# A change to a kernel

A Trainium2 kernel in raw Bass. Each change is traced through the code before it is run; then its result is given, and at the end why.

## The inputs

From the reference program:

~~~python
kernel_name = 'mk_conv_attn_hybrid_d2_conv_nhwc256_r4_748602'
~~~

The reference program's inputs, by name, type and shape:

~~~text
x: float32 [8, 16, 16, 64]
L0_conv_om_kernel: float32 [3, 3, 64, 27]
L0_conv_om_bias: float32 [27]
L0_conv_kernel: float32 [576, 64]
L0_conv_bias: float32 [1, 1, 1, 64]
L1_attn_ln_gamma: float32 [64]
L1_attn_ln_beta: float32 [64]
L1_attn_f_in_proj_w: float32 [256, 64]
L1_attn_f_conv_w: float32 [128, 1, 4]
L1_attn_f_conv_b: float32 [128]
L1_attn_f_x_proj_w: float32 [48, 128]
L1_attn_f_dt_proj_w: float32 [128, 16]
L1_attn_f_dt_proj_b: float32 [128]
L1_attn_f_A_log: float32 [128, 16]
L1_attn_f_D: float32 [128]
L1_attn_f_out_proj_w: float32 [64, 128]
L1_attn_b_in_proj_w: float32 [256, 64]
L1_attn_b_conv_w: float32 [128, 1, 4]
L1_attn_b_conv_b: float32 [128]
L1_attn_b_x_proj_w: float32 [48, 128]
L1_attn_b_dt_proj_w: float32 [128, 16]
L1_attn_b_dt_proj_b: float32 [128]
L1_attn_b_A_log: float32 [128, 16]
L1_attn_b_D: float32 [128]
L1_attn_b_out_proj_w: float32 [64, 128]
L1_ffn_W_gat: float32 [64, 16]
L1_ffn_att_src: float32 [4, 4]
L1_ffn_att_dst: float32 [4, 4]
L1_ffn_b_gat: float32 [16]
L1_ffn_ln_gamma: float32 [16]
L1_ffn_ln_beta: float32 [16]
L1_ffn_W1: float32 [4, 64, 128]
L1_ffn_b1: float32 [4, 128]
L1_ffn_W2: float32 [4, 128, 64]
L1_ffn_b2: float32 [4, 64]
L1_ffn_edge_index: int32 [2, 262144]
~~~

## The kernel

This version passes the check below. Parts that the changes do not touch are left out, as marked.

~~~python
from contextlib import ExitStack
import concourse.bass as bass
from concourse import mybir
P = 128
BATCH, HEIGHT, WIDTH, C = 8, 16, 16, 64
SEQ = HEIGHT * WIDTH
T = BATCH * SEQ
NT = T // P
K2 = 9
OM = 3 * K2
OMW = 32
DI, DS, DTR, TAPS = 128, 16, 16, 4
SEQP = SEQ + 2 * (TAPS - 1)
HALF = T // 2
EDGES = 262144
EPP = EDGES // P
LAST = T - 1
HI, LO = 32, 64
HALVED, QUARTER, TOP = EPP // 2, EPP // 4, 16
LIST = QUARTER + 2 * TOP
LIST_AT = HALVED + QUARTER
KEYS = LIST_AT + LIST
HCH = LIST // 2
CHUNKS = [(e, HCH) for e in range(0, LIST, HCH)]
SRC_BITS = 14
OWNER0 = P // 2
KEY0 = 1 << 24
NO_KEY = -float(1 << 26)
CAP = 56
W = 56
ROUNDS = CAP // 8
OMQ = 4
TPQ = NT // OMQ
DVE_TAPS, POOL_TILES = [5, 4], 2
NPO = T // P
W_AT = (0, 16, 32, 46, W)
PE_HEADS = 2
WCH = len(W_AT) - 1
COUNT_AT, BASE_AT, TABLE_AT = (4, 7), 9, 13
HATS_AT = (2, 5, 8)
WC_MAX = max(b - a for a, b in zip(W_AT, W_AT[1:]))
POOL_NODES = 5
EARLY, MIDDLE = 2, 4
HIDDEN_AFTER = ((4, 5), (6, 7), (), ())
SUMS_AFTER = (5, 6)
HEADS, EXP = 4, 4
HE = HEADS * EXP
ROW = HE + HEADS
FOLD = C + ROW
JB = 6
J_BANK = ((0, 6, 2), (6, 12, 3), (12, 16, 0))
WMAMBA = 2 * 8 * 16
HID = 2 * C
LW = 32
BIG = 1.0e30
GROUP = 4
SLOTS = GROUP + 1
XK_STREAM, LN_STREAM, COPY_STREAM, Z_STREAM, STATS_STREAM = (24, 20), 26, 10, 12, 14
LEFT_COLUMN = 9 + (P // LW) * 33
LEFT_ROUND = 4 + 8 * LEFT_COLUMN
# ... lines 61 to 63 left out
ALU = mybir.AluOpType
ACT = mybir.ActivationFunctionType
AX = mybir.AxisListType.X
class Link:
    def __init__(self, eng, sem):
        self.eng, self.sem, self.n = eng, sem, 0
    def __call__(self, ins):
        self.go(ins)
        self.wait()
    def go(self, ins):
        self.n += 1
        ins.then_inc(self.sem, 1)
    def wait(self):
        self.eng.wait_ge(self.sem, self.n)
def program(nc, a, out):
    with ExitStack() as ctx:
        def sb(name, shape, dt=F32):
            return ctx.enter_context(nc.sbuf_tensor(name, shape, dt))
        def sem(name):
            return ctx.enter_context(nc.semaphore(name))
        ps = ctx.enter_context(nc.psum_tensor("ps", [P, 8, 512], F32))
        def banks(lo, n, parts=P):
            return ps[0:parts, lo:lo + n, :].rearrange("p b n -> p (b n)")
        class Arena:
            def __init__(self, name, words):
                self.mem, self.words, self.top = sb(name, [P, words]), words, 0
            def __call__(self, n, dt=F32, parts=P):
                lo, words = self.top, n if dt != BF16 else (n + 1) // 2
                self.top += words
                assert self.top <= self.words, self.top
                v = self.mem[0:parts, lo:lo + words]
                return v if dt == F32 else v.bitcast(dt)
# ... lines 96 to 98 left out
        ph = sb("ph", [P, 1])
        pl = sb("pl", [P, 1])
# ... lines 101 to 104 left out
        iota_n = sb("iota_n", [P, P], BF16)
# ... lines 106 to 138 left out
        om = sb("om", [P, NT, OM])
        msk = sb("msk", [P, NT, K2])
# ... lines 141 to 150 left out
        run = sb("run", [P, CAP])
        slot = sb("slot", [P, CAP])
        dig = sb("dig", [P, 2, CAP])
        base_b = sb("base_b", [P, P], BF16)
        ell = sb("ell", [P, 2, W])
# ... lines 156 to 168 left out
        amax = sb("amax", [P, HEADS, NPO])
        mx = sb("mx", [P, HEADS, NPO])
        mcur = sb("mcur", [P, HEADS, NPO])
        den = sb("den", [P, HEADS, NPO])
        acc = sb("acc", [P, HEADS, EXP, NPO])
        g1 = sb("g1", [P, HEADS, NPO])
        g2 = sb("g2", [P, HEADS, NPO])
        g4 = sb("g4", [P, HEADS, EXP, NPO])
        agg = sb("agg", [P, NPO, HE])
        un = acc[:].rearrange("p h x j -> p (h x j)").rearrange("p (t c) -> p t c", t=TPQ)
        hr_words = hrow[:].rearrange("p j r -> p (j r)")
        fold = hr_words[:, 0:2 * FOLD]
        cent = hr_words[0:C, 2 * FOLD:2 * FOLD + 2 * C]
        att_blk = hr_words[0:HE, 2 * FOLD + 2 * C:2 * FOLD + 2 * C + HEADS]
        o_wt = [g4[:].rearrange("p h x j -> p (h x j)")[0:C, DI * d:DI * d + DI] for d in range(2)]
        at_words = atmp[:].rearrange("p j n -> p (j n)")
        st16 = at_words[:, 0:6 * NPO].rearrange("p (j s) -> p j s", s=6)
        mv16 = at_words[:, 6 * NPO:8 * NPO].rearrange("p (j s) -> p j s", s=2)
        gs = sb("gs", [P, 6, NPO])
        sc = sb("sc", [P, NPO, EXP])
        gate = sb("gate", [P, NPO, EXP])
        pause = sb("pause", [P, 4])
        left_row = sb("left_row", [P, ROW + 1])
        left_idx = sb("left_idx", [P, 2], I32)
        m8 = sb("m8", [P, 8])
        ar = Arena("arena", 26800)
        one_hi = ar(HI * HCH, BF16).rearrange("p (v e) -> p v e", v=HI)
        one_lo = ar(LO * HCH, BF16).rearrange("p (v e) -> p v e", v=LO)
        s_buf = [ar(K2 * SEQ).rearrange("p (k y x) -> p k y x", k=K2, x=WIDTH)]
        s_t = [ar(2 * K2 * P).rearrange("p (n q) -> p n q", n=2 * K2) for _ in range(2)]
        xk = [ar(2 * K2 * C).rearrange("p (t n) -> p t n", t=2) for _ in range(2)]
        wy = ar(NT * K2 * HEIGHT).rearrange("p (t k y) -> p t k y", t=NT, k=K2)
        wy_end = ar.top
        ar.top = 0
        src_i = ar(EPP, I32)
        dst_i = ar(EPP, I32)
        e_off = ar(EPP)
# ... lines 206 to 210 left out
        third, fourth = ar(QUARTER), ar(QUARTER)
        code, code_src, code_lo, code_hi = (ar(LIST, I32) for _ in range(4))
        counted = ar(LIST)
        ar.top = 0
        own1 = ar(CAP * P, BF16).rearrange("p (c q) -> p c q", c=CAP)
        look = ar(CAP * P, BF16).rearrange("p (c q) -> p c q", c=CAP)
        pay = ar(CAP * 2 * W, BF16).rearrange("p (c h w) -> p c h w", c=CAP, h=2)
        slot1 = ar(CAP * W, BF16).rearrange("p (c w) -> p c w", c=CAP)
        key_tmp = ar(KEYS + CAP, BF16)
        assert ar.top <= (HI + LO) * HCH // 2
        ar.top = wy_end
        cw_b = [ar(TAPS * DI).rearrange("p (k c) -> p k c", k=TAPS) for _ in range(2)]
        om_t = s_t[1].rearrange("p n q -> p (n q)")[:, 0:TPQ * P]
        ar.top = 0
        xnt = ar(BATCH * SEQP).rearrange("p (b s) -> p b s", b=BATCH)
        x0_at = ar.top
        xs, zs, dtv, uu = ([ar(T)] for _ in range(4))
        bc3 = [ar(T, BF16) for _ in range(2)]
        wg_t = xs[0][0:HE, 0:2 * C]
        loop_at = ar.top
        da = [ar(HALF) for _ in range(2)]
        hh = [ar(HALF) for _ in range(2)]
        gg = [ar(HALF) for _ in range(2)]
        x1_at = ar.top
        for x in (xs, zs, dtv, uu):
            x.append(ar(T))
        ar.top = loop_at
        sp_ln = [ar(T)]
        sp_c = [ar(T)]
        r1 = [ar(T, parts=64)]
        ar.top = 0
        vt = ar(T // 2)
        v_tok, d_tok = (ar(NT * C).rearrange("p (t c) -> p t c", t=NT) for _ in range(2))
        hid = [ar(HID * 8) for _ in range(2)]
        assert ar.top <= x0_at + 2 * T
        ar.top = x0_at + 2 * T
        a_e, b_e = (ar(HEADS * NPO * W).rearrange("p (h j w) -> p h j w", h=HEADS, j=NPO) for _ in range(2))
# ... lines 248 to 255 left out
        def chunk_products(wc):
            return prod[:, 0:HE * NPO * wc].rearrange("p (h x j w) -> p h x j w", h=HEADS, x=EXP, j=NPO)
        def chunk_sums(c):
            return ps[:, 2 + c % 2, 0:PE_HEADS * EXP * NPO]
        def chunk_rows(wc):
            return nb_t[:, 0:ROW * wc].rearrange("p (r w) -> p r w", r=ROW)
        def chunk_weights(wc):
            return e_c[:, 0:HEADS * NPO * wc].rearrange("p (h j w) -> p h j w", h=HEADS, j=NPO)
# ... lines 264 to 274 left out
        wx = br(NT * K2 * WIDTH).rearrange("p (t k x) -> p t k x", t=NT, k=K2)
# ... lines 276 to 300 left out
        res_d = nc.dram_tensor("res_scratch", [T, C], F32).ap()
        tab_d = nc.dram_tensor("node_rows", [T, ROW], F32).ap()
        cnt_d = nc.dram_tensor("hist_scratch", [4, T], F32).ap()
        left_d = nc.dram_tensor("left_scratch", [1, P * (ROW + 1)], F32).ap()
# ... lines 305 to 319 left out
        PRE = ("f_", "b_")
        edge_v = a["edges"].rearrange("r (p e) -> r p e", p=P)
        @block.sync
        def _(sp):
# ... lines 324 to 327 left out
            for r in range(2):
                sp.dma_start(w_om2[C * r:C * r + C, :, 0:OM], om_k[r]).then_inc(s["wconv_in"], 16)
            sp.dma_start(w_om1[:, :, 0:OM], om_k[2]).then_inc(s["wconv_in"], 16)
            sp.dma_start(b_om[:], a["om_bias"].to_broadcast([P, OM])).then_inc(s["wconv_in"], 16)
            sp.dma_start(w_cv[:], a["kernel"].rearrange("(k c) n -> c k n", c=C)).then_inc(s["wconv_in"], 16)
            sp.dma_start(b_cv[:], a["bias"].to_broadcast([P, C])).then_inc(s["wconv_in"], 16)
            sp.dma_start(src_i, edge_v[0]).then_inc(s["edge_in"], 16)
            sp.dma_start(dst_i, edge_v[1]).then_inc(s["edge_in"], 16)
# ... lines 336 to 385 left out
        def _(g):
# ... lines 387 to 390 left out
            g.sem_inc(s["ident_ready"], 1)
            g.memset(w_om2[:, :, OM:OMW], 0.0).then_inc(s["ompad_ready"], 1)
            g.memset(w_om1[:, :, OM:OMW], 0.0).then_inc(s["ompad_ready"], 1)
            k(g.memset(pairmat[:], 0.5))
            pv = pairmat[:].rearrange("p (g two) -> p g two", two=2)
# ... lines 396 to 425 left out
            def tap_weights(d):
                for r in range(2):
                    rr, tap = slice(C * r, C * r + C), (r if d == 0 else 1 - r)
                    g.tensor_tensor(w_tap[d][rr], in_w[d][rr, 0:DI].unsqueeze(1).to_broadcast([C, TAPS // 2, DI]), cw_b[d][rr, tap:TAPS:2, :],
                                    ALU.mult).then_inc(s["taps_ready"], 1)
                    g.wait_ge(s["taps_ready"], 2 * d + r + 1)
# ... lines 432 to 435 left out
            for i in range(POOL_TILES):
                kk, nk = slice(DVE_TAPS[i], K2), K2 - DVE_TAPS[i]
                g.tensor_tensor(s_buf[i % 2][:, kk], wy[:, i, kk].unsqueeze(3).to_broadcast([P, nk, HEIGHT, WIDTH]),
                                wx[:, i, kk].unsqueeze(2).to_broadcast([P, nk, HEIGHT, WIDTH]), ALU.mult).then_inc(s["s2_ready"], 1)
            g.wait_ge(s["const_ready"], 1)
            g.wait_ge(s["cw_in"], 96)
# ... lines 442 to 450 left out
            def uu_of(d):
                g.wait_ge(s["dt_ready"], d + 1)
                g.tensor_tensor(uu[d], dtv[d], xs[d], ALU.mult).then_inc(s["uu_ready"], 1)
                g.wait_ge(s["uu_ready"], d + 1)
            uu_of(0)
            g.wait_ge(s["bc_ready"], 2)
            def own_b(grp, blk):
                d, c0 = blk // 2, (blk % 2) * HALF
                g.wait_ge(s["c_ready"], grp * SLOTS + 2)
                g.tensor_tensor(bx, uu[d][:, c0:c0 + HALF], bx, ALU.mult).then_inc(s["bx_ready"], 1)
            def with_c(grp):
                for r in range(GROUP):
                    n = grp * GROUP + r
                    g.wait_ge(s["scan_ready"], n + 3)
                    g.wait_ge(s["c_ready"], grp * SLOTS + (r + 3))
                    g.wait_ge(s["g_used"], n + 1)
                    g.tensor_tensor(gg[r % 2], hh[r % 2], cs[r % 2], ALU.mult).then_inc(s["g_ready"], 1)
# ... lines 468 to 513 left out
        def _(pe):
# ... lines 515 to 538 left out
            def om_turn():
                pe.wait_ge(s["omt_ready"], 1)
                for i in range(TPQ):
                    m = pe.transpose(ps[:, 5, P * i:P * i + P], om_t[:, P * i:P * i + P], ident[:])
                m.then_inc(s["om_ready"], 1)
            def xk_part(n):
                b, tau, hf = n // 4, (n // 2) % 2, n % 2
                if n >= 1:
                    pe.wait_ge(s["xk_ready"], n)
                pe.matmul(ps[:, 7, 0:288], xc[:, b, P * tau:P * tau + P],
                          w_cv[:].rearrange("p k n -> p (k n)")[:, 288 * hf:288 * hf + 288], start=True, stop=True).then_inc(s["xk_psum"], 1)
# ... lines 550 to 563 left out
            def owners_before():
                pe.wait_ge(s["own_ready"], 1)
                pe.wait_ge(s["hist_ready"], 1)
                for c in range(CAP):
                    m = pe.matmul(ps[:, 4, P:2 * P], tri[:], own1[:, c, :], start=(c == 0), stop=(c == CAP - 1))
                m.then_inc(s["base_psum"], 1)
            def slot_table():
                pe.wait_ge(s["pay_ready"], 1)
                for c in range(CAP):
                    m = pe.matmul(ps[:, 4, 2 * P:2 * P + 2 * W], own1[:, c, :], pay[:, c, :, :].rearrange("p h w -> p (h w)"),
                                  start=(c == 0), stop=(c == CAP - 1))
                m.then_inc(s["ell_psum"], 1)
            def hist_chunk(ch):
                pe.wait_ge(s["onehot_ready"], ch + 1)
                for e in range(0, CHUNKS[ch][1], 4):
                    for q in range(4):
                        m = pe.matmul(ps[32 * q:32 * q + 32, 4, 0:LO], one_hi[:, :, e + q], one_lo[:, :, e + q],
                                      start=(ch == 0 and e == 0), stop=(ch == len(CHUNKS) - 1 and e == CHUNKS[ch][1] - 4),
                                      tile_position=(0, 32 * q))
                m.then_inc(s["onehot_used"], 1)
            def stream(n, bank, c0=0):
                for _ in range(n):
                    pe.matmul(ps[:, bank, c0:512], tri[:], iota_n[:, c0 // 4:].unsqueeze(1).to_broadcast([P, 4, P - c0 // 4]), start=True, stop=True)
# ... lines 587 to 593 left out
            for i in range(NT):
# ... lines 595 to 621 left out
                if i == NT - 2:
                    pe.wait_ge(s["fold_ready"], 3)
                    pe.matmul(ps[:, 7, 192 + HE:192 + ROW], wg_t, att_blk, start=True, stop=True).then_inc(s["fold_psum"], 1)
                if i < NT - 2:
                    xk_part(5 + 2 * i)
# ... lines 627 to 669 left out
            def project_z(d):
                for hf in range(2):
                    pe.wait_ge(s["xs_ready"], 2 * d + hf + 1)
                    for q in (2 * hf, 2 * hf + 1):
                        m = pe.matmul(ps[:, 4 * d + q, :], in_w[d][0:C, DI:2 * DI], xnt[0:C, 2 * q:2 * q + 2, TAPS - 1:TAPS - 1 + SEQ],
                                      start=True, stop=True)
                    m.then_inc(s["z_psum"], 1)
            def project_bc(d):
                for hf in range(2):
                    pe.wait_ge(s["z_ready"], 2 * d + hf + 1)
                    for q in (2 * hf, 2 * hf + 1):
                        m = pe.matmul(ps[0:96, 4 * d + q, :], xp_w[d][:], xs[d][:, 512 * q:512 * q + 512], start=True, stop=True)
                    m.then_inc(s["dbc_psum"], 1)
            def project_dt(d):
                for hf in range(2):
                    pe.wait_ge(s["rest_ready"], 2 * d + hf + 1)
                    for q in (2 * hf, 2 * hf + 1):
                        m = pe.matmul(ps[:, 4 * d + q, :], dt_w[d][:], xs[d][:, 512 * q:512 * q + 512], start=True, stop=True)
                    m.then_inc(s["dt_psum"], 1)
# ... lines 689 to 696 left out
            def rows(d, hf, i0, n, e):
                pe.wait_ge(s["scan_ready"], n + 1)
                for q in range(2):
                    m = pe.matmul(ps[:, 6 * e + q, :], sel[:, i0].to_broadcast([96, P]),
                                  bc3[d][0:96, hf * HALF + 512 * q:hf * HALF + 512 * q + 512], start=True, stop=True)
                m.then_inc(s["b_psum"], 1)
            def rows_c(d, hf, i0, slot):
                pe.wait_ge(s["c_ready"], slot + 1)
                for q in range(2):
                    m = pe.matmul(ps[:, 2 + q, :], sel[:, i0].to_broadcast([96, P]),
                                  bc3[d][0:96, hf * HALF + 512 * q:hf * HALF + 512 * q + 512], start=True, stop=True)
                m.then_inc(s["c_psum"], 1)
            def add_state(n, e):
                pe.wait_ge(s["g_ready"], n + 3)
                for q in range(2):
                    m = pe.matmul(ps[:, 4 + q, :], ident[:], gg[e][:, 512 * q:512 * q + 512], start=False, stop=True, skip_group_check=True)
                m.then_inc(s["g_used"], 1)
            def skip_path(blk):
                d, c0 = blk // 2, (blk % 2) * HALF
                for q in range(2):
                    pe.matmul(ps[:, 4 + q, :], diag_d[d][:], xs[d][:, c0 + 512 * q:c0 + 512 * q + 512], start=True, stop=True)
            def first_rows(blk):
                d, hf = blk // 2, blk % 2
                pe.wait_ge(s["bc_ready"], d + 1)
                rows_c(d, hf, slice(GROUP - 1, GROUP), 4 * blk * SLOTS)
                for e in range(2):
                    rows(d, hf, slice(e, e + 1), 16 * blk + e, e)
                    if e == 0 and blk == 0:
                        skip_path(0)
                    rows_c(d, hf, slice(DS + e, DS + e + 1), 4 * blk * SLOTS + 1 + e)
# ... lines 727 to 754 left out
            def token_out(grp, j):
                j0, j1, bank = J_BANK[grp]
                return ps[:, bank, FOLD * (j - j0):FOLD * (j - j0) + FOLD]
            def out_first(grp):
                j0, j1, bank = J_BANK[grp]
                for j in range(j0, j1, 2):
                    pe.matmul(ps[:, bank, FOLD * (j - j0):FOLD * (j - j0) + 2 * FOLD], res_t[:, j // 2, :], fold, start=(j == j0), stop=True,
                              skip_group_check=True)
                for j in range(j0, j1):
                    pe.matmul(token_out(grp, j), zs[0][:, j:T:NPO], o_w[0][:], start=False, stop=True, skip_group_check=True)
# ... lines 765 to 785 left out
            def expert_bias(h):
                if h:
                    pe.wait_ge(s["eo_read"], 2)
                for bank in (0, 1, 4, 5):
                    pe.matmul(ps[:, bank, :], sel[:, 0:1].to_broadcast([96, P]), b2_part.unsqueeze(1).to_broadcast([96, 2, EXP * C]),
                              start=True, stop=True)
            def expert_out(n):
                h, e = n // EXP, n % EXP
                if e == 0:
                    expert_bias(h)
                pe.wait_ge(s["hid_ready"], n + 1)
                for jl in range(8):
                    o = 256 * (jl % 2) + C * e
                    at = 512 * (jl % 2) + P * (jl // 2)
                    m = pe.matmul(ps[:, 4 * (jl // 4) + (jl % 4) // 2, o:o + C], hid[n % 2][:, at:at + P], w2[:, e, :],
                                  start=False, stop=True, skip_group_check=True)
                m.then_inc(s["eo_psum"], 1)
            def slot_sums(c):
                wc = W_AT[c + 1] - W_AT[c]
                slots = prod[:, 0:PE_HEADS * EXP * NPO * wc].rearrange("p (q w) -> p q w", w=wc)
                pe.wait_ge(s["prod_ready"], c + 1)
                for w in range(wc):
                    m = pe.matmul(chunk_sums(c), ident[:], slots[:, :, w], start=(w == 0), stop=(w == wc - 1))
                m.then_inc(s["sums_done"], 1)
# ... lines 810 to 812 left out
            for n in range(2 * EXP):
# ... lines 814 to 822 left out
                if n in SUMS_AFTER:
                    slot_sums(SUMS_AFTER.index(n))
            expert_out(2 * EXP - 1)
            for c in range(len(SUMS_AFTER), WCH):
                slot_sums(c)
        @block.scalar
        def _(act):
            f = act.activation
            k = Link(act, s["act_step"])
            act.wait_ge(s["var_ready"], 1)
            f(gnv[:, 1, :], gnv[:, 0, :], ACT.Sqrt).then_inc(s["std_ready"], 1)
            act.wait_ge(s["const_ready"], 1)
            act.wait_ge(s["gn_ready"], 1)
            for b in range(BATCH):
                f(xpad[C:P, b, 1:1 + HEIGHT, 0:WIDTH], ps[C:P, b // 2, (b % 2) * SEQ:(b % 2) * SEQ + SEQ].rearrange("p (y x) -> p y x", x=WIDTH),
                  ACT.Identity, scale=gnv[C:P, 1, b:b + 1], bias=gnv[C:P, 2, b:b + 1]).then_inc(s["xhat2_ready"], 1)
            act.wait_ge(s["xhat_ready"], BATCH)
            f(xc.rearrange("p b (y x) -> p b y x", x=WIDTH), xpad[0:C, :, 1:1 + HEIGHT, 1:1 + WIDTH], ACT.Copy).then_inc(s["xc_ready"], 1)
            f(pause[:, 3:4], ident[:, 0:1], ACT.Sigmoid)
            act.wait_ge(s["omt_psum"], 1)
            f(om_t, ps[:, 4, :], ACT.Copy).then_inc(s["omt_ready"], 1)
            def hats(q):
                ii = slice(TPQ * q, TPQ * q + TPQ)
                act.wait_ge(s["off_ready"], q + 1)
                f(wx[:, ii], wx[:, ii], ACT.Abs, bias=pl[:]).then_inc(s["abs_step"], 1)
                f(wy[:, ii], wy[:, ii], ACT.Abs, bias=ph[:]).then_inc(s["abs_step"], 1)
                act.wait_ge(s["abs_step"], 2 * q + 1)
                f(wx[:, ii], wx[:, ii], ACT.Relu, scale=-1.0, bias=1.0)
                act.wait_ge(s["abs_step"], 2 * q + 2)
                f(wy[:, ii], wy[:, ii], ACT.Relu, scale=-1.0, bias=1.0)
                f(msk[:, ii], om[:, ii, 2 * K2:OM], ACT.Sigmoid).then_inc(s["hat_ready"], 1)
            def xk_copy(n):
                b, tau, hf = n // 4, (n // 2) % 2, n % 2
                act.wait_ge(s["xk_psum"], n + 1)
                if b >= 2:
                    act.wait_ge(s["conv_out"], 2 * b - 2)
                f(xk[b % 2][:, tau, 288 * hf:288 * hf + 288], ps[:, 7, 0:288], ACT.Copy).then_inc(s["xk_ready"], 1)
            def ln_root(n):
                sl = slice(TPQ * (n // 2), TPQ * (n // 2) + TPQ)
                act.wait_ge(s["ln_var"], n + 1)
                f(lns[:, 4, sl], lns[:, 3, sl], ACT.Sqrt).then_inc(s["ln_std"], 1)
            for n in range(4):
                xk_copy(n)
                if n == 1:
                    hats(0)
            for i in range(NT):
                if i >= 2:
                    act.wait_ge(s["conv_out"], i - 1)
                for q in range(3):
                    n = 3 * i + q
                    act.wait_ge(s["st_psum"], n + 1)
                    f(s_t[i % 2][:, 6 * q:6 * q + 6, :].rearrange("p n q -> p (n q)"), banks(2 * (n % 2), 2)[:, 0:6 * P], ACT.Copy).then_inc(s["st_ready"], 1)
                    if q == 1 and i < NT - 2:
                        xk_copy(4 + 2 * i)
                if i in HATS_AT:
                    hats(HATS_AT.index(i) + 1)
                if i == NT - 2:
                    act.wait_ge(s["fold_psum"], 2)
                    f(wg_t, ps[0:HE, 7, 0:2 * C], ACT.Copy).then_inc(s["fold_ready"], 1)
                    for r in range(2):
                        rr, at = slice(C * r, C * r + C), FOLD * r + C
                        f(fold[rr, at:at + HE], ps[rr, 7, 192:192 + HE], ACT.Copy).then_inc(s["fold_ready"], 1)
                if i >= 6 and i % 2 == 0:
                    ln_root(i // 2 - 3)
                if i < NT - 2:
                    xk_copy(5 + 2 * i)
                if i == NT - 2:
                    act.wait_ge(s["fold_psum"], 3)
                    for r in range(2):
                        rr, at = slice(C * r, C * r + C), FOLD * r + C + HE
                        f(fold[rr, at:at + HEADS], ps[rr, 7, 192 + HE:192 + ROW], ACT.Copy).then_inc(s["fold_ready"], 1)
                elif i == NT - 1:
                    act.wait_ge(s["fold_psum"], 5)
                    for d in range(2):
# ... lines 897 to 899 left out
            act.wait_ge(s["s2_ready"], POOL_TILES)
            for part in range(2):
                sl = slice(0, NT - TPQ) if part == 0 else slice(NT - TPQ, NT)
                act.wait_ge(s["xn_ready"], 3 + part)
                f(xn2[:, sl, 0, :], x_tok[:, sl], ACT.Copy)
                f(xn2[:, sl, 1, :], x_tok[:, sl], ACT.Copy).then_inc(s["xn2_ready"], 1)
                if part == 0:
                    ln_root(6)
                    ln_root(7)
            act.wait_ge(s["gb_in"], 32)
            act.wait_ge(s["da_zero"], 1)
            for part in range(2):
                act.wait_ge(s["xnt_psum"], part + 1)
                bb = slice(0, 6) if part == 0 else slice(6, 8)
                for r in range(2):
                    rr = slice(C * r, C * r + C)
                    f(xnt[rr, bb, TAPS - 1 - r:TAPS - 1 - r + SEQ], ps[rr, 3 * part:3 + part, :].rearrange("p b n -> p (b n)").rearrange("p (b s) -> p b s", s=SEQ),
                      ACT.Identity, scale=gb[rr, 0:1], bias=gb[rr, 1:2]).then_inc(s["xnt_ready"], 1)
            for d in range(2):
                act.wait_ge(s["dtw_psum"], 2)
                f(dt_w[d][:], ps[:, 7, DI * d:DI * d + DI], ACT.Copy).then_inc(s["dtw_ready"], 1)
            cols = [slice(HALF * hf, HALF * hf + HALF) for hf in range(2)]
            def silu_z(d):
                for hf in range(2):
                    act.wait_ge(s["z_psum"], 2 * d + hf + 1)
                    f(zs[d][:, cols[hf]], banks(4 * d + 2 * hf, 2), ACT.Silu).then_inc(s["z_ready"], 1)
            for d in range(2):
                for hf in range(2):
                    act.wait_ge(s["xs_psum"], 2 * d + hf + 1)
                    f(xs[d][:, cols[hf]], banks(4 * d + 2 * hf, 2), ACT.Silu, bias=vec[d][:, 0:1]).then_inc(s["xs_ready"], 1)
            silu_z(0)
            silu_z(1)
# ... lines 932 to 935 left out
            for d in range(2):
                for hf in range(2):
                    act.wait_ge(s["dt_psum"], 2 * d + hf + 1)
                    if d == 0:
                        f(dtv[d][:, cols[hf]], banks(2 * hf, 2), ACT.Relu, bias=vec[d][:, 1:2]).then_inc(s["sp_relu"], 1)
                    f(uu[d][:, cols[hf]], banks(4 * d + 2 * hf, 2), ACT.Abs, bias=vec[d][:, 1:2]).then_inc(s["sp_abs"], 1)
                act.wait_ge(s["sp_abs"], 2 * d + 2)
                f(uu[d], uu[d], ACT.Exp, scale=-1.0).then_inc(s["sp_exp"], 1)
            act.wait_ge(s["wmamba_in"], WMAMBA)
            for d in range(2):
                f(neg_a[d][:], neg_a[d][:], ACT.Exp).then_inc(s["nega_ready"], 1)
            for d in range(2):
                act.wait_ge(s["sp_exp"], d + 1)
                f(sp_ln[d], uu[d], ACT.Ln, bias=1.0).then_inc(s["sp_ln"], 1)
            for d in range(2):
                act.wait_ge(s["nega_ready"], d + 1)
                f(neg_a[d][:], neg_a[d][:], ACT.Copy, scale=-1.0).then_inc(s["nega_ready"], 1)
            def b_copy(grp):
                act.wait_ge(s["c_psum"], grp * SLOTS + 1)
                f(bx, banks(2, 2), ACT.Copy).then_inc(s["c_ready"], 1)
            def states(grp, src, lo, d, column):
                for r in range(GROUP):
                    n, e = grp * GROUP + r, r % 2
                    act.wait_ge(s["scan_ready"], n + 1)
                    f(da[e].rearrange("p (b s) -> p b s", s=SEQ)[:, :, lo:lo + SEQ - 1], src, ACT.Exp,
                      scale=neg_a[d][:, column(r)]).then_inc(s["da_ready"], 1)
                    if r == 0:
                        b_copy(grp)
# ... lines 964 to 985 left out
            def hidden(n):
                h, e = n // EXP, n % EXP
                act.wait_ge(s["hid_psum"], n + 1)
                if n >= 2:
                    act.wait_ge(s["eo_psum"], n - 1)
                f(hid[n % 2], banks(6, 2), ACT.Gelu, bias=b1[:, e:e + 1]).then_inc(s["hid_ready"], 1)
                if e == 0 and h:
                    experts_read()
            def experts_read():
                act.wait_ge(s["eo_psum"], EXP)
                for hf in range(2):
                    j0 = 4 * hf
                    f(eo[:, j0:j0 + 4].rearrange("p j e c -> p (j e c)"), banks(4 * hf, 2), ACT.Copy).then_inc(s["eo_read"], 1)
# ... lines 999 to 1025 left out
        def _(v):
            k = Link(v, s["dve_step"])
            def bc(ap, axis, n):
                shape = list(ap.unsqueeze(axis).shape)
                shape[axis] = n
                return ap.unsqueeze(axis).to_broadcast(shape)
# ... lines 1032 to 1068 left out
            def fold_keys(upper, lower, src, n):
                k.go(tt(upper, src[:, 0:n], src[:, n:2 * n], ALU.max))
                k(tt(lower, src[:, 0:n], src[:, n:2 * n], ALU.min))
            def sift(upper, lower, to, step):
                def pairs(x):
                    return x.rearrange("p (a two b) -> p a two b", two=2, b=step)
                k(tt(pairs(to), pairs(upper), pairs(lower)[:, :, ::-1, :], ALU.min))
                k(tt(pairs(upper), pairs(upper), pairs(lower)[:, :, ::-1, :], ALU.max))
            def take_top(src, at):
                for r in range(TOP // 8):
                    o = listed[:, at + 8 * r:at + 8 * r + 8]
                    k(v.max(out=o, in_=src))
                    k(v.match_replace(out=src, in_to_replace=o, in_values=src, imm_value=NO_KEY))
            fold_keys(first, second, edge, HALVED)
            sift(first, second, keys[:, 0:HALVED], HALVED // 2)
            def read_om():
                v.wait_ge(s["om_ready"], 1)
                tt(om[:].rearrange("p (q i) n -> p i q n", q=OMQ), ps[:, 5, :].rearrange("p (i q n) -> p i q n", i=TPQ, q=OMQ)[:, :, :, 0:OM],
                   b_om[:].unsqueeze(1).unsqueeze(1).to_broadcast([P, TPQ, OMQ, OM]), ALU.add).then_inc(s["om_read"], 1)
            def offsets(q):
                ii = slice(TPQ * q, TPQ * q + TPQ)
                for i2 in range(2):
                    jj = slice(TPQ * q + i2, TPQ * q + TPQ, 2)
                    k.go(tt(wy[:, jj], bc(om[:, jj, 0:2 * K2:2], 3, HEIGHT),
                            bc(iota_y[:, i2, :].rearrange("p (k y) -> p k y", k=K2), 1, TPQ // 2), ALU.add))
                tt(wx[:, ii], bc(om[:, ii, 1:2 * K2:2], 3, WIDTH), bc(iota_x[:], 1, TPQ), ALU.add).then_inc(s["off_ready"], 1)
            def masks(q):
                ii = slice(TPQ * q, TPQ * q + TPQ)
                v.wait_ge(s["hat_ready"], q + 1)
                k(ts(msk[:, ii], msk[:, ii], 2.0, None, ALU.mult))
                tt(wx[:, ii], wx[:, ii], bc(msk[:, ii], 3, WIDTH), ALU.mult).then_inc(s["wx_ready"], 1)
            read_om()
            v.wait_ge(s["om_read"], 1)
            offsets(0)
            take_top(keys[:, 0:HALVED], QUARTER)
            def second_fold():
                upper = listed[:, 0:QUARTER]
                fold_keys(upper, third, first, QUARTER)
                sift(upper, third, fourth, QUARTER // 2)
                sift(upper, fourth, third, QUARTER // 4)
                sift(upper, third, keys[:, HALVED:LIST_AT], QUARTER // 8)
                take_top(keys[:, HALVED:LIST_AT], QUARTER + TOP)
            def digits():
                k(ts(code, listed, -1.0, None, ALU.mult))
                k.go(ts(code_src, code, (1 << SRC_BITS) - 1, None, ALU.bitwise_and))
                k.go(ts(code_lo, code, SRC_BITS - 1, 2 * (LO - 1), ALU.arith_shift_right, ALU.bitwise_and))
                k(ts(code_hi, code, SRC_BITS + 6, None, ALU.arith_shift_right))
                k.go(stt(out=lo_b[:], in0=code_src, scalar=float(LAST), in1=code_lo, op0=ALU.is_lt, op1=ALU.add))
                k.go(v.tensor_copy(hi_b[:], code_hi))
                k(ts(counted, code_src, LAST - 0.5, NO_KEY, ALU.is_gt, ALU.mult))
                k(tt(listed, listed, counted, ALU.add))
            def conv_sum(i):
                v.wait_ge(s["conv_out"], i + 1)
                tt(x_tok[:, i, :], x_tok[:, i, :], ps[:, 5 + i % 2, 0:C], ALU.add).then_inc(s["t1_ready"], 1)
# ... lines 1123 to 1136 left out
            def spread(g, src):
                half = slice(TPQ * (g % 2), TPQ * (g % 2) + TPQ)
                for j in range(TPQ):
                    k.go(v.bn_stats(out=st6[:, half, :][:, j, :], in_=src[:, j, :]))
                k.wait()
                for j in range(TPQ):
                    k.go(v.bn_aggr(out=mv[:, half, :][:, j, :], in_=st6[:, half, :][:, j, :]))
                k.wait()
                sl = slice(TPQ * g, TPQ * g + TPQ)
                ts(lns[:, 3, sl], mv[:, half, 1], 1e-5, None, ALU.add).then_inc(s["ln_var"], 1)
            def scaled(g, n, dst, src, done):
                sl = slice(TPQ * g, TPQ * g + TPQ)
                v.wait_ge(s["ln_std"], n)
                k(v.reciprocal(lns[:, 5, sl], lns[:, 4, sl]))
                for j in range(TPQ):
                    m = ts(dst[:, j, :], src[:, j, :], mv[:, TPQ * (g % 2) + j, 0:1], lns[:, 5, TPQ * g + j:TPQ * g + j + 1], ALU.subtract, ALU.mult)
                    if done is not None and j == TPQ - 1:
                        m.then_inc(done, 1)
                    else:
                        k.go(m)
                k.wait()
            def ln_first(g):
                v.wait_ge(s["t1_ready"], TPQ * g + TPQ)
                spread(g, x_tok[:, TPQ * g:TPQ * g + TPQ])
            def ln_second(g):
                sl = slice(TPQ * g, TPQ * g + TPQ)
                scaled(g, 2 * g + 1, un, x_tok[:, sl], None)
                tt(x_tok[:, sl], x_tok[:, sl], un, ALU.add).then_inc(s["res_ready"], 1)
                spread(g, un)
            def ln_end(g):
                v.wait_ge(s["res_out"], 16 * g + 16)
                scaled(g, 2 * g + 2, x_tok[:, TPQ * g:TPQ * g + TPQ], un, s["xn_ready"])
            def onehots(ch, part):
                e0, en = CHUNKS[ch]
                if part == 0 and ch:
# ... lines 1172 to 1181 left out
            def extract(r):
                k(v.max(out=comp[:, 8 * r:8 * r + 8], in_=listed))
                k(v.match_replace(out=listed, in_to_replace=comp[:, 8 * r:8 * r + 8], in_values=listed, imm_value=NO_KEY))
            def taps(i):
                if i >= 2:
                    v.wait_ge(s["st_psum"], 3 * i - 3)
                kk = slice(0, DVE_TAPS[i] if i < POOL_TILES else K2)
                tt(s_buf[i % 2][:, kk], bc(wy[:, i, kk], 3, WIDTH), bc(wx[:, i, kk], 2, HEIGHT), ALU.mult).then_inc(s["s_ready"], 1)
            def edge_digits():
                k(ts(key_i[:], comp, -1.0, None, ALU.mult))
# ... lines 1192 to 1194 left out
                k(ts(int_a[:, 0, :], key_i[:], 4, 127, ALU.arith_shift_right, ALU.bitwise_and))
                k(ts(dig[:, 0, :], int_a[:, 0, :], 1.0, None, ALU.add))
                k(ts(int_a[:, 1, :], key_i[:], SRC_BITS, 15, ALU.arith_shift_right, ALU.bitwise_and))
                k(ts(int_a[:, 2, :], key_i[:], 15, None, ALU.bitwise_and))
                k(stt(out=dig[:, 1, :], in0=int_a[:, 2, :], scalar=16.0, in1=int_a[:, 1, :], op0=ALU.mult, op1=ALU.add))
                k(v.memset(same[:, 0:1], 0.0))
                k(tt(same[:, 1:CAP], owner[:, 1:CAP], owner[:, 0:CAP - 1], ALU.is_equal))
                k(v.tensor_tensor_scan(run[:], same[:], same[:], 0.0, ALU.mult, ALU.add))
            def owner_rows():
                v.wait_ge(s["onehot_used"], len(CHUNKS))
                v.tensor_copy(hist_s[:], ps[:, 4, 0:LO]).then_inc(s["hist_ready"], 1)
                tt(own1, bc(iota_n[:], 1, CAP), bc(owner_b[:], 2, P), ALU.is_equal).then_inc(s["own_ready"], 1)
            def ranks():
                v.wait_ge(s["own_ready"], 1)
                v.wait_ge(s["base_psum"], 1)
                k(ts(base_b[:], ps[:, 4, P:2 * P], float(P), None, ALU.min))
                k(tt(look, own1, bc(base_b[:], 1, CAP), ALU.mult))
            def slots():
                for half in (P // 2, P // 4, P // 8):
                    k(tt(look[:, :, 0:half], look[:, :, 0:half], look[:, :, half:2 * half], ALU.add))
                k(v.tensor_reduce(out=slot[:], in_=look[:, :, 0:P // 8], axis=AX, op=ALU.add))
                v.sem_inc(s["look_read"], 1)
                k(tt(slot[:], slot[:], run[:], ALU.add))
            def payload():
                k(tt(slot1, bc(iota_n[:, 0:W], 1, CAP), bc(slot[:], 2, W), ALU.is_equal))
                k.go(tt(pay[:, :, 0, :], slot1, bc(dig[:, 0, :], 2, W), ALU.mult))
                tt(pay[:, :, 1, :], slot1, bc(dig[:, 1, :], 2, W), ALU.mult).then_inc(s["pay_ready"], 1)
            def left_over():
                k(ts(same[:], slot[:], W - 0.5, -2.0 * NO_KEY, ALU.subtract, ALU.mult))
                k(tt(comp, same[:], comp, ALU.min))
                ts(key_tmp, keys[:], 0.5 - KEY0, 0.0, ALU.is_gt, ALU.add, accum_out=nleft[:, 0:1]).then_inc(s["left_count"], 1)
            def slot_list():
                v.wait_ge(s["ell_psum"], 1)
                v.tensor_copy(ell[:].rearrange("p h w -> p (h w)"), ps[:, 4, 2 * P:2 * P + 2 * W]).then_inc(s["ell_read"], 1)
                v.wait_ge(s["ell_read"], 1)
                k(v.tensor_copy(ell_i[:, 0, :], ell[:, 1, :]))
                k(ts(ell_i[:, 1, :], ell_i[:, 0, :], 4, None, ALU.arith_shift_right))
                k(ts(ell_i[:, 2, :], ell_i[:, 0, :], 15, None, ALU.bitwise_and))
                k(ts(jslot[:, 1, :], ell[:, 0, :], 1.0, 0.0, ALU.subtract, ALU.max))
                k(ts(jslot[:, 0, :], ell[:, 0, :], 0.5, -100.0, ALU.is_lt, ALU.mult))
                k(tt(jslot[:, 0, :], jslot[:, 0, :], ell_i[:, 2, :], ALU.add))
                stt(out=src_idx[:], in0=jslot[:, 1, :], scalar=16.0, in1=ell_i[:, 1, :], op0=ALU.mult, op1=ALU.add).then_inc(s["idx_ready"], 1)
                k(tt(pen[:], bc(jslot[:, 0, :], 1, NPO), bc(iota_j[:], 2, W), ALU.is_equal))
                k(ts(pen[:], pen[:], 1.0, BIG, ALU.subtract, ALU.mult))
            def left_rounds():
                v.wait_ge(s["left_psum"], 1)
                k(v.reduce_max(nleft[0:1, 1:2], ps[0:1, 4, 3 * P:4 * P], AX))
                k(ts(nleft_i[0:1, 1:2], nleft[0:1, 1:2], 7.0, None, ALU.add))
                ts(nleft_i[0:1, 0:1], nleft_i[0:1, 1:2], 3, None, ALU.arith_shift_right).then_inc(s["left_known"], 1)
            def ahead(i):
                if i == 7:
                    edge_digits()
                elif i == 10:
                    owner_rows()
                elif i == 12:
                    ranks()
                if i % TPQ == 0:
                    masks(i // TPQ)
                    v.wait_ge(s["wx_ready"], i // TPQ + 1)
            def behind(i):
                if i == 2:
                    digits()
                    onehots(0, 0)
                elif i == 3:
                    offsets(1)
                    onehots(0, 1)
                    onehots(0, 2)
                elif i == 4:
                    onehots(0, 3)
                elif i == 5:
                    for r in range(4):
                        extract(r)
                elif i == 6:
                    for r in range(4, ROUNDS):
                        extract(r)
                    offsets(2)
                elif i == 7:
                    ln_first(0)
                    onehots(1, 0)
                elif i == 8:
                    for part in range(1, 4):
                        onehots(1, part)
                elif i == 9:
                    ln_second(0)
                    offsets(3)
                elif i == 10:
                    ln_end(0)
                elif i == 11:
                    ln_first(1)
                elif i == 12:
                    slots()
                elif i == 13:
                    ln_second(1)
                    payload()
                elif i == 14:
                    left_over()
                elif i == 15:
                    ln_end(1)
                    ln_first(2)
            masks(0)
            v.wait_ge(s["wx_ready"], 1)
            taps(0)
            taps(1)
            second_fold()
            v.wait_ge(s["xb_ready"], 1)
            for i in range(2, NT):
                ahead(i)
                taps(i)
                if i >= 4:
                    conv_sum(i - 4)
                behind(i)
            conv_sum(NT - 4)
            ln_second(2)
            conv_sum(NT - 3)
            slot_list()
            for r in range(2):
                rr = slice(C * r, C * r + C)
                k(v.memset(xnt[rr, :, 0:TAPS - 1 - r], 0.0))
                m = v.memset(xnt[rr, :, TAPS - 1 - r + SEQ:SEQP], 0.0)
                if r:
                    m.then_inc(s["da_zero"], 1)
                else:
                    k(m)
            conv_sum(NT - 2)
            ln_end(2)
            conv_sum(NT - 1)
            ln_first(3)
            ln_second(3)
            ln_end(3)
            left_rounds()
            def rests(d):
                for hf in range(2):
                    cols = slice(HALF * hf, HALF * hf + HALF)
                    v.wait_ge(s["hi_ready"], 2 * d + hf + 1)
                    tt(r1[d][:, cols], banks(4 * d + 2 * hf, 2, 64), bc3[d][0:64, cols], ALU.subtract).then_inc(s["rest_ready"], 1)
            def middles(d):
                v.wait_ge(s["rest_ready"], 2 * d + 2)
                v.tensor_copy(bc3[d][0:64, :], r1[d]).then_inc(s["mid_ready"], 1)
            def softplus_low(d):
                v.wait_ge(s["sp_exp"], d + 1)
                k(ts(sp_c[d], uu[d], 1.0, 1.0, ALU.add, ALU.subtract))
                k(tt(sp_c[d], uu[d], sp_c[d], ALU.subtract))
            def softplus_sum(d):
                v.wait_ge(s["sp_ln"], d + 1)
                k(tt(sp_c[d], sp_c[d], sp_ln[d], ALU.add))
                v.wait_ge(s["sp_relu"], 2 * d + 2)
                tt(dtv[d], dtv[d], sp_c[d], ALU.add).then_inc(s["dt_ready"], 1)
            def no_decay(d):
                first = 0 if d == 0 else SEQ - 1
                k(v.memset(da[0].rearrange("p (b s) -> p b s", s=SEQ)[:, :, first:first + 1], 0.0))
                v.memset(da[1].rearrange("p (b s) -> p b s", s=SEQ)[:, :, first:first + 1], 0.0).then_inc(s["da_zero"], 1)
# ... lines 1346 to 1378 left out
            def gated(blk):
                d, c0 = blk // 2, (blk % 2) * HALF
                v.wait_ge(s["g_used"], 16 * blk + 18)
                tt(zs[d][:, c0:c0 + HALF], zs[d][:, c0:c0 + HALF], banks(4, 2), ALU.mult).then_inc(s["yg_ready"], 1)
# ... lines 1383 to 1404 left out
            def tokens(grp):
                j0, j1, bank = J_BANK[grp]
                return ps[:, bank, 0:FOLD * (j1 - j0)].rearrange("p (j n) -> p j n", n=FOLD)
# ... lines 1408 to 1434 left out
            def lrelu(dst, src):
                return stt(out=dst, in0=src, scalar=0.2, in1=src, op0=ALU.mult, op1=ALU.max)
# ... lines 1437 to 1460 left out
            def flat(x):
                return x.rearrange("p h j w -> p (h j) w")
            ad2, mc2 = adst[:].rearrange("p h j -> p (h j)"), mcur[:].rearrange("p h j -> p (h j)")
            def left_edges(n, c, at):
                done = [0]
                def step(ins):
                    done[0] += 1
                    ins.then_inc(s["left_step"], 1)
                    v.wait_ge(s["left_step"], at + done[0])
# ... lines 1470 to 1519 left out
            def add_sums(c):
                v.wait_ge(s["sums_done"], c + 1)
                k(tt(acc[:, 0:PE_HEADS], acc[:, 0:PE_HEADS],
                     chunk_sums(c).rearrange("p (h x j) -> p h x j", h=PE_HEADS, x=EXP), ALU.add))
# ... lines 1524 to 1598 left out
INS = ["x", "att_blk", "om_kernel", "om_bias", "kernel", "bias", "edges", "ln_gb", "w_gat", "att", "rows16", "w1", "b1", "w2", "b2"] + [
# ... lines 1600 to 1602 left out
    def c(v):
        return np.ascontiguousarray(v)
# ... lines 1605 to 1619 left out
        def m(n):
            return np.asarray(w["L1_attn_" + p + n])
# ... lines 1622 to 1631 left out
def kernel(**inputs):
    import numpy as np
    import concourse.bacc as bacc
    from concourse.bass_utils import run_bass_kernel_spmd
    nc = bacc.Bacc("TRN2", target_bir_lowering=False, num_devices=1)
    arrays = laid_out(**{n: np.asarray(v) for n, v in inputs.items()})
    a = {n: nc.dram_tensor("dram_" + n, arrays[n].shape, mybir.dt.from_np(arrays[n].dtype), kind="ExternalInput").ap() for n in INS}
    out = nc.dram_tensor("out", [T, C], F32, kind="ExternalOutput").ap()
    program(nc, a, out)
    r = run_bass_kernel_spmd(nc, [{"dram_" + n: arrays[n] for n in INS}], core_ids=[0])
    return r.results[0]["out"].reshape(BATCH, HEIGHT, WIDTH, C)
~~~

## The check

Each version is built for the chip and then run in the instruction-level simulator with its race detector on. The run must end, and the outputs must be finite and agree with the reference within bounds. A version can fail by a data race, a semaphore race, a deadlock, NaN or inf, wrong values, a read of memory that it has not written, or a refusal by the build. The simulator fills memory that was never written with NaN and refuses most reads of bytes that still belong to an earlier tile.

## Change 1, to the kernel above

~~~diff
--- before.py
+++ after.py
@@ -36,7 +36,7 @@
 W_AT = (0, 16, 32, 46, W)
 PE_HEADS = 2
 WCH = len(W_AT) - 1
-COUNT_AT, BASE_AT, TABLE_AT = (4, 7), 9, 13
+COUNT_AT, BASE_AT, TABLE_AT = (4, 7), 9, 15
 HATS_AT = (2, 5, 8)
 WC_MAX = max(b - a for a, b in zip(W_AT, W_AT[1:]))
 POOL_NODES = 5
@@ -841,16 +841,22 @@
             f(pause[:, 3:4], ident[:, 0:1], ACT.Sigmoid)
             act.wait_ge(s["omt_psum"], 1)
             f(om_t, ps[:, 4, :], ACT.Copy).then_inc(s["omt_ready"], 1)
-            def hats(q):
+            def hats(q, steps=range(5)):
                 ii = slice(TPQ * q, TPQ * q + TPQ)
-                act.wait_ge(s["off_ready"], q + 1)
-                f(wx[:, ii], wx[:, ii], ACT.Abs, bias=pl[:]).then_inc(s["abs_step"], 1)
-                f(wy[:, ii], wy[:, ii], ACT.Abs, bias=ph[:]).then_inc(s["abs_step"], 1)
-                act.wait_ge(s["abs_step"], 2 * q + 1)
-                f(wx[:, ii], wx[:, ii], ACT.Relu, scale=-1.0, bias=1.0)
-                act.wait_ge(s["abs_step"], 2 * q + 2)
-                f(wy[:, ii], wy[:, ii], ACT.Relu, scale=-1.0, bias=1.0)
-                f(msk[:, ii], om[:, ii, 2 * K2:OM], ACT.Sigmoid).then_inc(s["hat_ready"], 1)
+                for step in steps:
+                    if step == 0:
+                        act.wait_ge(s["off_ready"], q + 1)
+                        f(wx[:, ii], wx[:, ii], ACT.Abs, bias=pl[:]).then_inc(s["abs_step"], 1)
+                    elif step == 1:
+                        f(wy[:, ii], wy[:, ii], ACT.Abs, bias=ph[:]).then_inc(s["abs_step"], 1)
+                    elif step == 2:
+                        act.wait_ge(s["abs_step"], 2 * q + 1)
+                        f(wx[:, ii], wx[:, ii], ACT.Relu, scale=-1.0, bias=1.0)
+                    elif step == 3:
+                        act.wait_ge(s["abs_step"], 2 * q + 2)
+                        f(wy[:, ii], wy[:, ii], ACT.Relu, scale=-1.0, bias=1.0)
+                    else:
+                        f(msk[:, ii], om[:, ii, 2 * K2:OM], ACT.Sigmoid).then_inc(s["hat_ready"], 1)
             def xk_copy(n):
                 b, tau, hf = n // 4, (n // 2) % 2, n % 2
                 act.wait_ge(s["xk_psum"], n + 1)
@@ -874,8 +880,10 @@
                     f(s_t[i % 2][:, 6 * q:6 * q + 6, :].rearrange("p n q -> p (n q)"), banks(2 * (n % 2), 2)[:, 0:6 * P], ACT.Copy).then_inc(s["st_ready"], 1)
                     if q == 1 and i < NT - 2:
                         xk_copy(4 + 2 * i)
-                if i in HATS_AT:
-                    hats(HATS_AT.index(i) + 1)
+                    if i in HATS_AT:
+                        hats(HATS_AT.index(i) + 1, (q,))
+                    elif i - 1 in HATS_AT and q < 2:
+                        hats(HATS_AT.index(i - 1) + 1, (3 + q,))
                 if i == NT - 2:
                     act.wait_ge(s["fold_psum"], 2)
                     f(wg_t, ps[0:HE, 7, 0:2 * C], ACT.Copy).then_inc(s["fold_ready"], 1)
@@ -1215,10 +1223,13 @@
                 k(v.tensor_reduce(out=slot[:], in_=look[:, :, 0:P // 8], axis=AX, op=ALU.add))
                 v.sem_inc(s["look_read"], 1)
                 k(tt(slot[:], slot[:], run[:], ALU.add))
-            def payload():
-                k(tt(slot1, bc(iota_n[:, 0:W], 1, CAP), bc(slot[:], 2, W), ALU.is_equal))
-                k.go(tt(pay[:, :, 0, :], slot1, bc(dig[:, 0, :], 2, W), ALU.mult))
-                tt(pay[:, :, 1, :], slot1, bc(dig[:, 1, :], 2, W), ALU.mult).then_inc(s["pay_ready"], 1)
+            def payload(part):
+                if part == 0:
+                    k(tt(slot1, bc(iota_n[:, 0:W], 1, CAP), bc(slot[:], 2, W), ALU.is_equal))
+                elif part == 1:
+                    k(tt(pay[:, :, 0, :], slot1, bc(dig[:, 0, :], 2, W), ALU.mult))
+                else:
+                    tt(pay[:, :, 1, :], slot1, bc(dig[:, 1, :], 2, W), ALU.mult).then_inc(s["pay_ready"], 1)
             def left_over():
                 k(ts(same[:], slot[:], W - 0.5, -2.0 * NO_KEY, ALU.subtract, ALU.mult))
                 k(tt(comp, same[:], comp, ALU.min))
@@ -1285,10 +1296,11 @@
                     slots()
                 elif i == 13:
                     ln_second(1)
-                    payload()
+                    payload(0)
                 elif i == 14:
-                    left_over()
+                    payload(1)
                 elif i == 15:
+                    payload(2)
                     ln_end(1)
                     ln_first(2)
             masks(0)
@@ -1306,6 +1318,9 @@
             conv_sum(NT - 4)
             ln_second(2)
             conv_sum(NT - 3)
+            left_over()
+            conv_sum(NT - 2)
+            ln_end(2)
             slot_list()
             for r in range(2):
                 rr = slice(C * r, C * r + C)
@@ -1315,8 +1330,6 @@
                     m.then_inc(s["da_zero"], 1)
                 else:
                     k(m)
-            conv_sum(NT - 2)
-            ln_end(2)
             conv_sum(NT - 1)
             ln_first(3)
             ln_second(3)
~~~

### Trace

**Step 1. Inventory of the diff.**
- `TABLE_AT` 13 → 15: moves PE's `slot_table` (reads `own1` and `pay`, writes bank 4 columns 256..367, increments `ell_psum`).
- `hats(q, steps)`: the same five ACT instructions on `wx`, `wy`, `msk`, with `off_ready`, `abs_step` and `hat_ready`, now selectable.
- ACT loop: steps 0, 1, 2 after the copies q = 0, 1, 2 of i = 2, 5, 8; steps 3, 4 after q = 0, 1 of i = 3, 6, 9.
- `payload(part)`: `slot1` at i=13, `pay[:,:,0]` at 14, `pay[:,:,1]` with `pay_ready` at 15.
- `left_over()` moves from i=14 to after `conv_sum(NT - 3)`.
- `conv_sum(NT - 2)` and `ln_end(2)` move ahead of `slot_list()` and the `xnt` memsets.

**Step 2. Hats counts.** For i=2: `HATS_AT.index(2)+1 = 1`, steps 0, 1, 2 at i=2, then 3 and 4 at i=3. Step 2 waits `abs_step` 3 and step 3 waits 4, both incremented earlier on ACT. `hats(0)` keeps all five. For i=5 and i=8 the numbers are 5/6 and 7/8. The counts agree.

**Step 3. Can ACT block for ever on `off_ready` at q=0?** At i=2 it has copied n=6, so `taps(2)` is done. DVE then needs `st_psum` 6 for `taps(3)`, already met, and `behind(3)` starts with `offsets(1)`. At i=5, `offsets(2)` in `behind(6)` needs `st_psum` 15 and `conv_out` 3; ACT has already seen 16 and 4. At i=8, `offsets(3)` in `behind(9)` needs `st_psum` 24, `conv_out` 6 and `ln_std` 1; ACT has seen 25 and 7, and `ln_root(0)` ran at i=6. The `onehot_used` wait of `onehots(1, 0)` rests on the PE count at i=4, before the i=8 copies. No cycle shows, though `onehots` is partly left out.

**Step 4. Do the masks still get their hats?** `masks(1)` at i=4 needs `hat_ready` 2, given after n=10 (`st_psum` 11, `conv_out` 2), which rests on `taps(3)`. `masks(2)` at i=8 rests on n=19 and `conv_out` 5, whose bank reuse would need `conv_sum(2)` at i=6. `masks(3)` at i=12 rests on n=28, and PE's `owners_before` at i=9 is served by `owner_rows` at i=10. All precede their masks. The sigmoid still follows both Relus on ACT, a strict FIFO by the Trainium skill's PSUM page, and `hat_ready` hangs on it.

**Step 5. Payload on DVE.** Between i=13 and 15, are `slot`, `dig` or `slot1` rewritten? `left_over`, which writes `same`, `comp` and `key_tmp`, now comes later; `dig` is written only in `edge_digits` at i=7. `pay[:,:,0]` is now waited for through `k`. DVE reaches `payload(2)` after `taps(15)` (`st_psum` 42) and `conv_sum(11)` (`conv_out` 12), neither needing PE's `slot_table` at i=15. No deadlock there on the printed lines.

**Step 6. What else lives on the bytes `slot_table` reads?** `ar.top = 0` precedes `own1 = ar(CAP * P, BF16)`: 7168 bf16, words 0..3583. `look` is 3584..7167, `pay` 7168..10303, `slot1` 10304..11871, and `key_tmp` 1068 words up to 12940, under the asserted 13056.
The later layout again starts from `ar.top = 0`: `xnt` takes 8 × 262 = 2096 words, so `x0_at` is 2096, and `xs[0]` takes 2096..4143. `wg_t = xs[0][0:HE, 0:2 * C]` is therefore partitions 0..15, words 2096..2223. That lies inside `own1`: bf16 elements 4192..4447, which is c=32 from q=96, all of c=33, and c=34 up to q=95.

**Step 7. When is `wg_t` written against the new read?** ACT at `i == NT - 2` = 14: `act.wait_ge(s["fold_psum"], 2)` and `f(wg_t, ps[0:HE, 7, 0:2 * C], ACT.Copy)`. Before the change PE issued `slot_table` in iteration 13. Now it is iteration 15. In PE's iteration 14 stands `pe.wait_ge(s["fold_ready"], 3)` followed by a matmul with `wg_t` as operand. ACT's three printed increments by then are the `wg_t` copy and two copies into `fold`, so `wg_t` is in memory before PE leaves iteration 14. `own1` is written only once, in `owner_rows` at i=10; nothing restores it.
Is this a race? The ACT write is ordered before the PE read through `fold_ready`, and after the `own1` write through `own_ready` and the PE stream. So it is an ordered overwrite, met on every schedule.

**Step 8. What does PE read?** For c = 32, 33, 34, `own1[:, c, :]` in partitions 0..15 holds fp32 words of folded weights viewed as bf16 pairs. The upper half of each word is a plausible weight; the lower half is raw mantissa bits acting as sign, exponent and fraction. There are 16 × 128 = 2048 such halves. About one in 256 has an all-ones exponent, so near eight would be inf or NaN, and many others are very large. Multiplied even by zeros of `pay`, inf or NaN gives NaN, and it spreads over all 112 columns of that output row in bank 4. Large values times `dig` (up to 128) can also reach inf. If the low bits happened to be benign, the slot table would still be wrong, as one-hot entries became weights.

**Step 9. What follows from it?** `slot_list` copies bank 4 into `ell`, then `ell_i`, `jslot` and `src_idx`. The non-finite numbers appear in PSUM and `ell` before any gather uses `src_idx`. Bad indices could later fetch wrong rows or go out of bounds; that gather is not printed.

**Step 10. Remaining moves.** `left_over` reads `keys`, `comp` and `slot`, and `key_tmp` (11872..12939) overlaps only `bc3[1]` and `da[0]`, used much later. `slot_list` still waits `ell_psum` before the `xnt` memsets over `own1`, and `da_zero` still follows it. `ln_end(2)` needs `ln_std` 6 and `res_out` 48, whose sources do not visibly rest on `slot_list`. PE's wait on `left_count` is left out.

**Step 11. Weighing.** The hats split closes by counts. The certain fault is `slot_table` at i=15 reading `own1` after ACT placed `wg_t` in it at i=14. Orderings exist on both sides, so a race report is unlikely. The first sign expected is NaN or inf in the slot table; finite wrong values are the next candidate.

Verdict before the run: it produces NaN or inf (chance of passing: 4 in 100).

### Result

The version produced NaN or inf.

~~~text
NonfiniteError: arena has 5 nan elements, 0.030517578125%
~~~

## Trying a fix

Steps 6 to 8 found this fault. The message's 16384 elements (5 NaN at 0.030517578125%) fit one 128 x 128 `own1[:, c, :]` operand in the arena, which `slot_table` reads at `TABLE_AT` 15 after `wg_t` overwrote part of it. A repair is other storage for `wg_t`; `agg` serves, and keeps the schedule.

~~~diff
--- before.py
+++ after.py
@@ -227,5 +227,5 @@
         xs, zs, dtv, uu = ([ar(T)] for _ in range(4))
         bc3 = [ar(T, BF16) for _ in range(2)]
-        wg_t = xs[0][0:HE, 0:2 * C]
+        wg_t = agg[:].rearrange("p j c -> p (j c)")[0:HE, 0:2 * C]
         loop_at = ar.top
         da = [ar(HALF) for _ in range(2)]
~~~

With `wg_t` in `agg`, ACT no longer touches `own1` before PE reads it at i=15. The view takes 128 of the 256 words of `agg` in 16 partitions, adds no storage and changes no count. `agg` is likely idle until the node aggregation, but its uses are left out. A second fault may remain hidden: PE's wait on `left_count` against the later `left_over`, or another early writer in the arena. The evidence still favours a pass. Chance of passing: 82 in 100.

The patched version passed the check.

The pass confirms that the overlap was the only fault the check met; the patched version was not run on a chip. The patch cures it, gives up no part of the change and adds no wait. "The message's 16384 elements" is a quotient, not printed. That `agg` is idle was a guess at left-out lines, as `likely` admits, and the run bears it out for this schedule.

## Why change 1 failed

The rule comes from the code: a buffer may reuse bytes only after their last reader. The passing kernel had the same overlap. `TABLE_AT` 13 protected it, by placing the table's matmuls ahead of iteration 14. A chip would be harmed too, because the ordered copy destroys one-hot entries that the table still needs; this was not run.

The trace in hindsight. Steps 6 to 8 decided it: the overlap, its order through `fold_ready`, and fp32 words read as bf16.

Step 9 is false in "appear in PSUM and `ell` before any gather": the message stops at the arena operand. Step 11's "first sign expected is NaN or inf in the slot table" fails likewise.

Step 8 is false in "`dig` (up to 128)": `dig[:, 0, :]` reaches 128, but `dig[:, 1, :]` is 16 times a value up to 15 plus a value up to 15, so it reaches 255. The conclusion is unchanged.

Step 10 is false in "overlaps only `bc3[1]` and `da[0]`": words 11872..12939 also meet `one_lo` (4352..13055), `sp_ln[0]` (from 12336) and `b_e` (9776..13359).

The first result settles that low halves do turn non-finite, and the pass of the patched version shows that the other moves are accepted by the check. Step 3 rested partly on left-out `onehots`, and step 7 on the unprinted use of `TABLE_AT`.

To carry over. When a read of an arena buffer is moved later, list by word range every view laid over the same bytes, and check that none is written on the bytes that the read needs between the buffer's own last write and the read's new place, even by a properly ordered write.
